# A change to a kernel

A Trainium2 kernel in raw Bass. Each change is traced through the code before it is run; then its result is given, and at the end why.

## The inputs

From the reference program:

~~~python
kernel_name = 'mk_seq_preln_d1_jaxref_r8_961147'
_drawn_inputs = setup_inputs
def setup_inputs(seed: int=0):
    np.random.seed(seed)
    _w = jnp.asarray
    def _L0_attn_setup():
        import jax, jax.numpy as jnp
        import numpy as np
        import math
        B, S, DM = (1, 256, 512)
        H, HKV, HD = (32, 8, 128)
        EPS = 1e-06
        NEG_INF = -1e+30
        def _alibi_slopes(n_heads: int) -> np.ndarray:
            start = 2 ** (-2 ** (-(math.log2(n_heads) - 3)))
            return np.array([start * start ** i for i in range(n_heads)], dtype=np.float32)
        def _rmsnorm(t, w):
            tf = t.astype(jnp.float32)
            inv = jax.lax.rsqrt(jnp.mean(tf * tf, axis=-1, keepdims=True) + EPS)
            return (tf * inv * w).astype(t.dtype)
        key = jax.random.key(seed)
        ks = jax.random.split(key, 5)
        std = 0.02
        return {'x': jax.random.normal(ks[0], (B, S, DM), dtype=jnp.float32), 'Wq': jax.random.normal(ks[1], (H * HD, DM), dtype=jnp.float32) * std, 'Wk': jax.random.normal(ks[2], (HKV * HD, DM), dtype=jnp.float32) * std, 'Wv': jax.random.normal(ks[3], (HKV * HD, DM), dtype=jnp.float32) * std, 'Wo': jax.random.normal(ks[4], (H * HD, DM), dtype=jnp.float32).T * (std / math.sqrt(2 * 32)), 'q_norm_w': jnp.ones((HD,), dtype=jnp.float32), 'k_norm_w': jnp.ones((HD,), dtype=jnp.float32)}
    _L0_attn_in = _L0_attn_setup()
    def _L0_ffn_setup():
        import jax, jax.numpy as jnp
        import numpy as np
        ALPHA = 32
        R = 16
        SCALING = ALPHA / R
        key = jax.random.key(seed)
        k1, k2, k3, k4 = jax.random.split(key, 4)
        B_, S, D = (4, 256, 512)
        H, r, O = (8, R, 512)
        x = jax.random.normal(k1, (B_, S, D), dtype=jnp.float32)
        A = jax.random.normal(k2, (H, r, D), dtype=jnp.float32) * 0.02
        Bm = jax.random.normal(k3, (H, O, r), dtype=jnp.float32) * 0.02
        Wr = jax.random.normal(k4, (H, D), dtype=jnp.float32) * 0.02
        br = jnp.zeros((H,), dtype=jnp.float32)
        return {'x': x, 'A': A, 'B': Bm, 'Wr': Wr, 'br': br}
    _L0_ffn_in = _L0_ffn_setup()
    _d = {'L0_attn_x': _L0_attn_in['x'], 'L0_attn_Wq': _L0_attn_in['Wq'], 'L0_attn_Wk': _L0_attn_in['Wk'], 'L0_attn_Wv': _L0_attn_in['Wv'], 'L0_attn_Wo': _L0_attn_in['Wo'], 'L0_attn_q_norm_w': _L0_attn_in['q_norm_w'], 'L0_attn_k_norm_w': _L0_attn_in['k_norm_w'], 'L0_ffn_A': _L0_ffn_in['A'], 'L0_ffn_B': _L0_ffn_in['B'], 'L0_ffn_Wr': _L0_ffn_in['Wr'], 'L0_ffn_br': _L0_ffn_in['br']}
    _x0 = _d['L0_attn_x']
    _d['L0_attn_x'] = jax.random.normal(jax.random.fold_in(jax.random.key(seed), 1), (2, 1024, 512), dtype=_x0.dtype)
    del _x0
    return _d
def setup_inputs(seed=0):
    import zlib
    import numpy as np
    out = dict(_drawn_inputs(seed))
    spreads = {'L0_attn_q_norm_w': (1.0, 0.6), 'L0_attn_k_norm_w': (1.0, 0.6), 'L0_ffn_br': (0.0, 0.1)}
    factors = {'L0_attn_Wq': 3.269, 'L0_attn_Wk': 3.268}
    for name, (base, spread) in spreads.items():
        noise = np.random.default_rng([zlib.crc32(name.encode()), seed]).standard_normal(out[name].shape)
        drawn = base * np.exp(spread * noise) if base else spread * noise
        out[name] = jnp.asarray(drawn.astype(out[name].dtype))
    for name, factor in factors.items():
        out[name] = (out[name] * factor).astype(out[name].dtype)
    return out
~~~

## The kernel

This version passes the check below. Parts that the changes do not touch are left out, as marked.

~~~python
import itertools
import math
from contextlib import ExitStack
import numpy as np
import concourse.bass as bass
from concourse import mybir
ALU = mybir.AluOpType
ACT = mybir.ActivationFunctionType
F32 = mybir.dt.float32
F32R = mybir.dt.float32r
P = 128
LN_EPS = 1e-5
# ... lines 13 to 19 left out
def attention_lora_block(nc, x, Wq, Wk, Wv, Wo, q_norm_w, k_norm_w, A, B, Wr, br, out):
    NB, S, DM = x.shape
    HD = q_norm_w.shape[0]
    H = Wq.shape[0] // HD
    NG = Wk.shape[0] // HD
    G = H // NG
    NE, RK, _ = A.shape
    NT = S // P
    C = DM // P
# ... lines 29 to 32 left out
    RING = 3
    LAG = RING - 1
    def q_parts(s):
        return [("q_part", s, c) for c in range(C)] + [("square_q", s)]
    def step(s, following):
        more_q = range(1, NT + 2 if following else NT)
        n = s
        turn = [("turn", "p", s - 1, j) for j in range(n)]
        value = [("values", s - 1, j) for j in range(n)]
        middle = [[turn[j + LAG], value[j]] for j in range(n - LAG)]
        last = value[max(0, n - LAG):]
        m = len(middle)
        cuts = [0, (m + 2) // 3, (2 * m + 2) // 3, m]
        part = [sum(middle[cuts[i]:cuts[i + 1]], []) for i in range(3)]
        weights = [[], [], [], []]
        if s == 0:
            weights = [[("turn", "wo", 0), ("turn", "wo", 1)], [("turn", "wo", 2)], [("turn", "wo", 3)], []]
        if following and NT - 4 <= s < NT - 2:
            weights[1] = [("turn", "wkv", s - (NT - 4))]
        if following and s == NT - 2:
            weights = [[("turn", "wq", 0)], [("turn", "wq", 1)], [("turn", "wq", 2), ("turn", "wq", 3)], []]
        plan = [("scores", s, 0)]
        plan += [("y", s - 2)] if s >= 2 else []
        plan += weights[0] + [("exp", s, 0)] + turn[:1]
        plan += [("scores", s, 1)] + turn[1:LAG] + part[0][:2] + [("exp", s, 1)] + weights[1] + part[0][2:]
        plan += [("scores", s, 2), ("invert", s, 0)] + part[1][:2] + weights[2] + [("exp", s, 2)]
        plan += [("normalise", s, 0), ("normalise", s, 1)] + part[1][2:]
        plan += [("norm_q", s + 1)] if s + 1 in more_q else []
        plan += [("scores", s, 3)] + part[2][:2] + weights[3] + [("exp", s, 3)] + part[2][2:]
        plan += [("turn", "q", s + 1)] if s + 1 in more_q else []
        q = q_parts(s + 2) if s + 2 in more_q and s + 2 < NT + 2 - (s == NT - 1) else []
        plan += q[:1] + last[:-1] + q[1:2] + [("invert", s, 1), ("normalise", s, 2), ("normalise", s, 3)] + last[-1:]
        return plan + q[2:] + ([("inv_q", s + 2)] if q else [])
    def tail(following):
        n, s = NT, NT - 1
        turn = [("turn", "p", s, j) for j in range(n)]
        value = [("values", s, j) for j in range(n)]
        pair = [[turn[j + LAG], value[j]] for j in range(n - LAG)]
        if not following:
            return [("y", NT - 2)] + turn[:LAG] + sum(pair, []) + value[n - LAG:] + [("y", NT - 1)]
        plan = [("kv", 0), ("y", NT - 2)] + turn[:LAG] + [("kv", 1)] + pair[0] + pair[1] + [("kv", 2)]
        plan += pair[2] + [("kv", 3), ("inv_k",)] + pair[3] + [("table", 0)] + pair[4] + pair[5]
        plan += value[n - 2:] + [("norm_k",)] + q_parts(NT + 1)[:2] + [("split_v",)] + q_parts(NT + 1)[2:]
        return plan + [("inv_q", NT + 1), ("turn", "k", 0), ("turn", "k", 1), ("table", 1), ("y", NT - 1), ("table", 2), ("table", 3)]
    PREPARE = ([("turn", "wkv", i) for i in range(C // 2)] + [("turn", "wq", c) for c in range(C)]
               + [("table", 0)] + [("kv", i) for i in range(NT // 2)] + [("inv_k",)] + q_parts(NT) + [("inv_q", NT)]
# ... lines 79 to 85 stand in the diff
            UNIT_X[i], n = n, n + 1
        if 0 <= i - 3 < NT:
            UNIT_LOW[i - 3], n = n, n + 1
    def signals(kind):
        return tuple(sum(x[0] == kind for x in plan) for plan in (PREPARE, GROUP, LAST_GROUP))
    q_counts = tuple(sum(x[0] == "q_part" and x[2] == C - 1 for x in plan) for plan in (PREPARE, GROUP, LAST_GROUP))
    COUNTS = {
        "turned": (3, NT, *signals("turn"), 2 * NT),
        "hi_done": (0, NT, *signals("turn"), 0),
        "lo_done": (3, NT, *signals("turn"), 2 * NT),
        "ln_stats": (0, NT, 0, 0, 0, NT), "ln_moments": (0, NT, 0, 0, 0, NT), "ln_var_eps": (0, 2, 0, 0, 0, 2),
        "ln_rstd": (0, 2, 0, 0, 0, 2), "xn_ready": (0, NT, 0, 0, 0, NT),
# ... lines 98 to 114 left out
    def batch_at(name, b):
        pro, ln, prep, grp, last, ffn = COUNTS[name]
# ... lines 117 to 121 left out
    def group_at(name, b, g):
        pro, ln, prep, grp, last, ffn = COUNTS[name]
        return batch_at(name, b) + g * grp + (ln + prep)
    def ffn_at(name, b):
        pro, ln, prep, grp, last, ffn = COUNTS[name]
        return batch_at(name, b) + (ln + prep + (NG - 1) * grp + last)
# ... lines 128 to 131 left out
    def follow(work, plan):
        for kind, *what in plan:
            if kind in work:
                work[kind](*what)
    with ExitStack() as ctx:
        def sb(name, shape, dt=F32):
# ... lines 138 to 140 left out
        def sem(name):
            return ctx.enter_context(nc.semaphore(name))
# ... lines 143 to 159 left out
        bias = sb("bias", [P, G, S])
# ... lines 161 to 166 left out
        oT_hi = sb("oT_hi", [P, G, P], F32R)
        oT_lo = sb("oT_lo", [P, G, P], F32R)
        arT = sb("arT", [P, C, P + NE])
        bT = sb("bT", [P, DM])
# ... lines 171 to 176 left out
        wq_norm = sb("wq_norm", [P, 1])
        wk_norm = sb("wk_norm", [P, 1])
        wk_scaled = sb("wk_scaled", [P, 1])
        br_row = sb("br_row", [P, NE])
        stats = sb("stats", [P, NT, 6])
        moments = sb("moments", [P, NT, 2])
        var_eps = sb("var_eps", [P, NT])
        rstd = sb("rstd", [P, NT])
# ... lines 185 to 193 left out
        f_neg_max = sb("f_neg_max", [P, NT])
        f_sum = sb("f_sum", [P, NT])
        f_inv_t = sb("f_inv_t", [P, NT])
        slots = probs[:].rearrange("p a h s -> p (a h) s")
        kv_raw = probs[:, 0, 0:2, :].rearrange("p a (t d) -> p (a t) d", d=2 * HD)
        k_norm = probs[:, 0, 2, :].rearrange("p (t d) -> p t d", d=HD)
        x_normed = slots[:, :, 0:DM]
# ... lines 201 to 209 stand in the diff
        turn_ps = [psum(f"turn_ps{i}", [P, 512]) for i in range(RING)]
        q_ps = psum("q_ps", [P, 512])
        o_ps = psum("o_ps", [P, 512])
        y_ps = psum("y_ps", [P, 512])
        sems = {name: sem(name) for name in COUNTS}
        ident_ready = sem("ident_ready")
        rel_ready = sem("rel_ready")
        tables_ready = sem("tables_ready")
        wk_scaled_ready = sem("wk_scaled_ready")
# ... lines 219 to 225 stand in the diff
        stored = sem("stored")
        block = ctx.enter_context(nc.Block())
        def run_plans(engine, run, b, with_group=False):
            def prepared(name):
                return prepare_at(name, b) + (COUNTS[name][2] - COUNTS[name][3])
            run(PREPARE, prepared, lambda name: prepare_at(name, b), *([0] if with_group else []))
            with engine.Fori(0, NG - 1) as g:
                run(GROUP, lambda name: group_at(name, b, g), lambda name: group_at(name, b, g),
                    *([g + 1] if with_group else []))
            run(LAST_GROUP, lambda name: group_at(name, b, NG - 1), lambda name: group_at(name, b, NG - 1),
                *([NG - 1] if with_group else []))
        @block.sync
        def _(sp):
            x_v = x.rearrange("b (t p) d -> b p t d", p=P)
            out_v = out.rearrange("b (t p) d -> b p t d", p=P)
# ... lines 241 to 244 left out
            def load_wqkv(g):
                sp.dma_start(wkv_raw[:, 0, :], wk_v[g]).then_inc(wkv_loaded, 16)
                sp.dma_start(wkv_raw[:, 1, :], wv_v[g]).then_inc(wkv_loaded, 16)
                sp.dma_start(wq_raw[:], wq_v[g]).then_inc(wq_loaded, 16)
            def load_wo(g):
                sp.dma_start(wo_raw[:], wo_v[g]).then_inc(wo_loaded, 16)
            wo_turned = units(GROUP)["wo", G - 1] + 1
            def load_next(b, g, following):
                sp.wait_ge(sems["turned"], group_at("turned", b, g))
# ... lines 254 to 267 stand in the diff
                with sp.Fori(0, NG - 1) as g:
# ... lines 269 to 287 stand in the diff
                act.wait_ge(sems["turned"], base + unit + 1)
                if scale is None:
                    nc.scalar.activation(target, source, ACT.Copy).then_inc(sems["hi_done"], 1)
                else:
                    nc.scalar.activation(target, source, ACT.Copy, scale=scale).then_inc(sems["hi_done"], 1)
            with act.Fori(0, NB) as b:
                base = ln_at("turned", b)
                for t in range(NT):
                    high(base, t, xnT_hi[:, :, t * P:(t + 1) * P],
                         turn_ps[t % RING][:].rearrange("p (c n) -> p c n", c=C))
                def run(plan, at, start):
                    unit_of = units(plan)
                    base = start("turned")
                    def turn(what, *which):
                        unit = unit_of[(what, *which)]
                        bank = turn_ps[unit % RING][:]
                        if what == "p":
                            high(base, unit, pT_hi[:, piece(*which) % RING, :], bank)
                        elif what == "q":
                            high(base, unit, qT_hi[:, which[0] % 2].rearrange("p h n -> p (h n)"), bank, wq_norm[:])
                        elif what == "k":
                            high(base, unit, kT_hi[:, which[0] * 512:(which[0] + 1) * 512], bank, wk_scaled[:])
                        elif what == "wkv":
                            i = which[0]
                            high(base, unit, wkvT_hi[:, 2 * i:2 * i + 2, :].rearrange("p c n -> p (c n)"), bank)
                        elif what == "wq":
                            high(base, unit, wqT_hi[:, which[0], :], bank)
                        elif what == "wo":
                            high(base, unit, woT_hi[:, which[0], :], bank)
                    def exp(s, h):
                        n = s * G + h
                        L = (s + 1) * P
                        act.wait_ge(sems["s_max"], at("s_max") + n + 1)
# ... lines 321 to 323 left out
                    def square_q(s):
                        act.wait_ge(sems["q_full"], at("q_full") + s - 1)
                        for h in range(G):
                            last = nc.scalar.activation(qn[:, h, :], q_ps[:, h * HD:(h + 1) * HD], ACT.Square,
                                                        accum_out=q_sum[:, h:h + 1])
                        last.then_inc(sems["q_squares"], 1)
                    def kv(i):
                        act.wait_ge(sems["kv_full"], start("kv_full") + i + 1)
                        for t in range(2):
                            last = nc.scalar.activation(k_norm[:, 2 * i + t, :], s_ps[:, 512 * (i % 2) + t * 2 * HD:][:, 0:HD],
                                                        ACT.Square, accum_out=k_sum[:, 2 * i + t:2 * i + t + 1])
                        last.then_inc(sems["kv_squares"], 1)
                    def split_v():
                        act.wait_ge(sems["kv_copied"], start("kv_copied") + NT // 2)
# ... lines 338 to 350 stand in the diff
                    nc.scalar.activation(f_weights[:, t, :], f_logits[:, t, :], ACT.Exp, bias=f_neg_max[:, t:t + 1],
                                         scale=-1.0, accum_out=f_sum[:, t:t + 1]).then_inc(sems["f_exp"], 1)
        @block.gpsimd
        def _(pool):
            nc.gpsimd.memset(ident[:], 0.0).then_inc(pool_step, 1)
            nc.gpsimd.iota(rel[:], [[1, S]], base=-(S - P), channel_multiplier=-1,
                           allow_small_or_imprecise_dtypes=True).then_inc(pool_step, 1)
# ... lines 358 to 364 left out
            def inverse_root(base_eps, target, eps_t, source, eps, n, name_eps, name_out):
                nc.gpsimd.tensor_tensor(eps_t, source, eps, ALU.add).then_inc(sems[name_eps], 1)
                pool.wait_ge(sems[name_eps], base_eps + 1)
                nc.gpsimd.tensor_tensor(target, eps_t, minus_half[:, 0:n], ALU.pow).then_inc(sems[name_out], 1)
            def layer_norm(at):
                half = NT // 2
                for i in range(2):
                    r = slice(i * half, (i + 1) * half)
                    pool.wait_ge(sems["ln_moments"], at("ln_moments") + half * (i + 1))
                    inverse_root(at("ln_var_eps") + i, rstd[:, r], var_eps[:, r], moments[:, r, 1], ln_eps[:], half,
                                 "ln_var_eps", "ln_rstd")
            with pool.Fori(0, NB) as b:
                layer_norm(lambda name: ln_at(name, b))
                def run(plan, at, start, g):
                    def inv_q(s):
                        n = at("q_sum_eps") + s - 2
                        pool.wait_ge(sems["q_squares"], at("q_squares") + s - 1)
                        inverse_root(n, q_inv_t[:], q_sum_eps_t[:], q_sum[:], rms_eps[:, 0:G], G, "q_sum_eps", "q_inv")
                    def inv_k():
# ... lines 384 to 386 left out
                    def normalise(s, h):
                        L = (s + 1) * P
                        if h % 2 == 0:
                            pool.wait_ge(sems["p_inv"], at("p_inv") + 2 * s + h // 2 + 1)
                        row = probs[:, s % 2, h, 0:L]
                        nc.gpsimd.tensor_tensor(row, row, p_inv_t[:, s % 2, h:h + 1].to_broadcast((P, L)),
                                                ALU.mult).then_inc(sems["p_ready"], 1)
                    def table(h):
                        if h == 0:
                            pool.wait_ge(sems["turned"], start("turned") + 1)
                        if plan is GROUP:
                            pool.wait_ge(sems["s_max"], at("s_max") + (NT - 1) * G + h + 1)
                        nc.gpsimd.tensor_tensor(bias[:, h, :], rel[:],
                                                slope_row[:, bass.ds(g * G + h, 1)].to_broadcast((P, S)),
                                                ALU.mult).then_inc(sems["bias_ready"], 1)
                    follow({"inv_q": inv_q, "inv_k": inv_k, "normalise": normalise, "table": table}, plan)
                run_plans(pool, run, b, True)
                layer_norm(lambda name: ffn_at(name, b))
        @block.vector
        def _(dve):
# ... lines 407 to 409 left out
            for h in range(H):
                last = nc.vector.memset(slope_row[:, h:h + 1], float(slopes[h]))
            last.then_inc(tables_ready, 1)
            dve.wait_ge(small_loaded, 48)
            carriers = itertools.count()
            def alone():
# ... lines 416 to 442 stand in the diff
                    nc.vector.tensor_tensor(target, source, high.bitcast(F32), ALU.subtract).then_inc(sems["lo_done"], 1)
                else:
                    nc.vector.scalar_tensor_tensor(target, source, scale, high.bitcast(F32), ALU.mult,
# ... lines 446 to 453 stand in the diff
                    cols = slice(t * P, (t + 1) * P)
                    low(base, t, xnT_lo[:, :, cols], turn_ps[t % RING][:].rearrange("p (c n) -> p c n", c=C),
                        xnT_hi[:, :, cols])
                def run(plan, at, start):
                    unit_of = units(plan)
                    base = start("hi_done")
                    def turn(what, *which):
                        unit = unit_of[(what, *which)]
                        bank = turn_ps[unit % RING][:]
                        if what == "p":
                            r = piece(*which) % RING
                            low(base, unit, pT_lo[:, r, :], bank, pT_hi[:, r, :])
                        elif what == "q":
                            flat = "p h n -> p (h n)"
                            low(base, unit, qT_lo[:, which[0] % 2].rearrange(flat), bank, qT_hi[:, which[0] % 2].rearrange(flat),
                                wq_norm[:])
                        elif what == "k":
                            cols = slice(which[0] * 512, (which[0] + 1) * 512)
                            low(base, unit, kT_lo[:, cols], bank, kT_hi[:, cols], wk_scaled[:])
                        elif what == "wkv":
                            chunks = slice(2 * which[0], 2 * which[0] + 2)
                            low(base, unit, wkvT_lo[:, chunks, :].rearrange("p c n -> p (c n)"), bank,
                                wkvT_hi[:, chunks, :].rearrange("p c n -> p (c n)"))
                        elif what == "wq":
# ... lines 478 to 484 stand in the diff
                            dve.wait_ge(sems["bias_ready"], at("bias_ready") - G + h + 1)
                        dve.wait_ge(sems["s_full"], at("s_full") + n + 1)
                        alone()
                        at_col = 512 * (h % 2) if L <= 512 else 0
                        nc.vector.tensor_tensor_reduce(
                            out=probs[:, s % 2, h, 0:L], in0=s_ps[:, at_col:at_col + L], in1=bias[:, h, S - L:S],
                            scale=-1.0, scalar=BIG, op0=ALU.add, op1=ALU.min,
                            accum_out=neg_max[:, s % 2, h:h + 1]).then_inc(sems["s_max"], 1)
                    def invert(s, i):
                        n = s * G + 2 * i + 1
                        dve.wait_ge(sems["p_exp"], at("p_exp") + n + 1)
                        nc.vector.reciprocal(p_inv_t[:, s % 2, 2 * i:2 * i + 2],
                                             p_sum[:, s % 2, 2 * i:2 * i + 2]).then_inc(sems["p_inv"], 1)
                    def norm_q(s):
                        dve.wait_ge(sems["q_inv"], at("q_inv") + s - 1)
                        nc.vector.tensor_tensor(qn[:], q_ps[:].rearrange("p (h d) -> p h d", h=G),
                                                q_inv_t[:].unsqueeze(2).to_broadcast((P, G, HD)),
                                                ALU.mult).then_inc(sems["q_normed"], 1)
                    def kv(i):
# ... lines 504 to 507 left out
                    def norm_k():
                        dve.wait_ge(sems["kv_copied"], start("kv_copied") + NT // 2)
                        dve.wait_ge(sems["k_inv"], start("k_inv") + 1)
                        nc.vector.tensor_tensor(k_norm[:], kv_raw[:, :, 0:HD],
                                                k_inv_t[:].unsqueeze(2).to_broadcast((P, NT, HD)),
                                                ALU.mult).then_inc(sems["k_normed"], 1)
                    def split_v():
# ... lines 515 to 531 stand in the diff
                def y_ready(t):
                    if t == 0:
                        dve.wait_ge(sems["y_added"], fat("y_added"))
                layer_norm(fat, y_ready)
                for i in range(NT + 4):
                    if i < NT:
                        dve.wait_ge(sems["turned"], fat("turned") + UNIT_X[i] + 1)
                        nc.vector.tensor_copy(x_turned[:, i, :], turn_ps[UNIT_X[i] % RING][:]).then_inc(sems["lo_done"], 1)
# ... lines 540 to 546 left out
                    if 0 <= i - 2 < NT:
# ... lines 548 to 551 left out
                        nc.vector.tensor_scalar(f_gates[:, t, :], f_weights[:, t, :], f_inv_t[:, t:t + 1],
                                                NE * LORA_SCALING, ALU.mult, ALU.mult).then_inc(sems["f_gate"], 1)
                        dve.wait_ge(sems["f_gate"], fat("f_gate") + t + 1)
                        nc.vector.tensor_tensor(low_gated[:, t, :].rearrange("p (h r) -> p h r", r=RK),
                                                (q_ps, o_ps)[t % 2][:, 0:P].rearrange("p (h r) -> p h r", r=RK),
                                                f_gates[:, t, :].unsqueeze(2).to_broadcast((P, NE, RK)),
                                                ALU.mult).then_inc(sems["f_low"], 1)
                    if 0 <= i - 3 < NT:
                        t = i - 3
                        dve.wait_ge(sems["turned"], fat("turned") + UNIT_LOW[t] + 1)
                        nc.vector.tensor_copy(low_turned[:, t, :], turn_ps[UNIT_LOW[t] % RING][:, 0:P]).then_inc(sems["lo_done"], 1)
                    if 0 <= i - 4 < NT:
                        t = i - 4
                        dve.wait_ge(sems["f_out"], fat("f_out") + t + 1)
                        nc.vector.tensor_tensor(y[:, t, :], y_ps[:], y[:, t, :], ALU.add).then_inc(sems["f_added"], 1)
        @block.tensor
        def _(pe):
# ... lines 569 to 577 stand in the diff
                for i, ((a_hi, a_lo), (b_hi, b_lo)) in enumerate(pairs):
                    for k, (a, m) in enumerate(((a_hi, b_hi), (a_hi, b_lo), (a_lo, b_hi))):
                        last = nc.tensor.matmul(target, a, m, start=start and i == 0 and k == 0,
# ... lines 581 to 590 stand in the diff
                    pe.wait_ge(sems["xn_ready"], ln_at("xn_ready", b) + t + 1)
                    turn(base, t, [x_normed[:, t, c * P:(c + 1) * P] for c in range(C)])
                def run(plan, at, start, g):
                    unit_of = units(plan)
                    base = start("lo_done")
                    ready = b * NG + g + 1
                    def turn_what(what, *which):
                        unit = unit_of[(what, *which)]
                        if what == "p":
                            s, j = which
                            if j == 0:
                                pe.wait_ge(sems["p_ready"], at("p_ready") + (s + 1) * G)
                            sources = [probs[:, s % 2, h, j * P:(j + 1) * P] for h in range(G)]
                        elif what == "q":
                            pe.wait_ge(sems["q_normed"], at("q_normed") + which[0])
                            sources = [qn[:, h, :] for h in range(G)]
                        elif what == "k":
                            if which[0] == 0:
                                pe.wait_ge(sems["k_normed"], start("k_normed") + 1)
                            sources = [k_norm[:, t, :] for t in range(4 * which[0], 4 * which[0] + 4)]
                        elif what == "wkv":
                            if which[0] == 0:
                                pe.wait_ge(wkv_loaded, 32 * ready)
                            sources = [wkv_raw[:, m, c * P:(c + 1) * P]
                                       for c in (2 * which[0], 2 * which[0] + 1) for m in range(2)]
                        elif what == "wq":
                            if which[0] == 0:
                                pe.wait_ge(wq_loaded, 16 * ready)
                            sources = [wq_raw[:, h, which[0] * P:(which[0] + 1) * P] for h in range(G)]
                        elif what == "wo":
                            if which[0] == 0:
                                pe.wait_ge(wo_loaded, 16 * (ready if plan is LAST_GROUP else ready - 1))
                            sources = [wo_raw[:, c, which[0] * P:(which[0] + 1) * P] for c in range(C)]
                        turn(base, unit, sources)
                    def q_part(s, c):
                        if c == 0:
                            if plan is PREPARE and s == NT:
                                pe.wait_ge(sems["lo_done"], base + unit_of["wq", C - 1] + 1)
                            elif plan is GROUP and s == NT:
                                pe.wait_ge(sems["lo_done"], base + unit_of["wq", C - 1] + 1)
                            if not (plan is PREPARE and s == NT):
                                pe.wait_ge(sems["q_normed"], at("q_normed") + s - 1)
                        tok = slice(s % NT * P, (s % NT + 1) * P)
                        last = split_product(q_ps[:], [((xnT_hi[:, c, tok], xnT_lo[:, c, tok]), (wqT_hi[:, c, :], wqT_lo[:, c, :]))],
                                             start=c == 0, stop=c == C - 1)
                        if c == C - 1:
                            last.then_inc(sems["q_full"], 1)
                    def scores(s, h):
                        L = (s + 1) * P
                        n = s * G + h
                        if h == 0 and s == 0:
                            pe.wait_ge(sems["lo_done"], base)
                        elif h == 0:
                            pe.wait_ge(sems["lo_done"], base + unit_of["q", s] + 1)
                        if L > 512:
                            pe.wait_ge(sems["s_max"], at("s_max") + n)
                        elif n >= 2:
                            pe.wait_ge(sems["s_max"], at("s_max") + n - 1)
                        for c in range(0, L, 512):
                            w = min(512, L - c)
                            at_col = 512 * (h % 2) if L <= 512 else c
                            last = split_product(s_ps[:, at_col:at_col + w],
                                                 [((qT_hi[:, s % 2, h, :], qT_lo[:, s % 2, h, :]),
                                                   (kT_hi[:, c:c + w], kT_lo[:, c:c + w]))])
                        last.then_inc(sems["s_full"], 1)
                    def kv(i):
                        if i == 0 and plan is PREPARE:
                            pe.wait_ge(sems["lo_done"], base + unit_of["wkv", C // 2 - 1] + 1)
                        elif i == 0:
                            pe.wait_ge(sems["s_max"], at("s_max") + NT * G)
                        if i >= 2:
                            pe.wait_ge(sems["kv_copied"], start("kv_copied") + i - 1)
                        for t in range(2):
                            tok = slice((2 * i + t) * P, (2 * i + t + 1) * P)
                            col = 512 * (i % 2) + t * 2 * HD
                            last = split_product(s_ps[:, col:col + 2 * HD],
                                                 [((xnT_hi[:, c, tok], xnT_lo[:, c, tok]), (wkvT_hi[:, c, :], wkvT_lo[:, c, :]))
                                                  for c in range(C)])
                        last.then_inc(sems["kv_full"], 1)
                    def values(s, j):
                        if s == 0:
                            pe.wait_ge(sems["v_lo_done"], at("v_lo_done"))
                        r = piece(s, j) % RING
                        pe.wait_ge(sems["lo_done"], base + unit_of["p", s, j] + 1)
                        last = split_product(o_ps[:], [((v_hi[:, j, :], v_lo[:, j, :]), (pT_hi[:, r, :], pT_lo[:, r, :]))],
                                             start=j == 0, stop=j == s)
                        if j == s:
                            last.then_inc(sems["o_full"], 1)
                    def y_product(s):
                        pe.wait_ge(sems["o_lo"], at("o_lo") + s + 1)
                        if s == 0:
                            pe.wait_ge(sems["lo_done"], base + unit_of["wo", G - 1] + 1)
                        else:
                            pe.wait_ge(sems["y_added"], at("y_added") + s)
# ... lines 685 to 691 left out
                for i in range(NT + 4):
                    if i < NT:
                        pe.wait_ge(sems["xn_ready"], fat("xn_ready") + i + 1)
                        turn(fat("lo_done"), UNIT_X[i], [x_normed[:, i, c * P:(c + 1) * P] for c in range(C)])
                    if 0 <= i - 1 < NT:
                        t = i - 1
                        pe.wait_ge(sems["lo_done"], fat("lo_done") + UNIT_X[t] + 1)
                        if t >= 2:
                            pe.wait_ge(sems["f_low"], fat("f_low") + t - 1)
                        for c in range(C):
                            last = nc.tensor.matmul((q_ps, o_ps)[t % 2][:, 0:P + NE], x_turned[:, t, c * P:(c + 1) * P],
                                                    arT[:, c, :], start=c == 0, stop=c == C - 1)
                        last.then_inc(sems["f_full"], 1)
# ... lines 705 to 708 left out
                    if 0 <= i - 4 < NT:
                        t = i - 4
                        pe.wait_ge(sems["lo_done"], fat("lo_done") + UNIT_LOW[t] + 1)
                        if t:
                            pe.wait_ge(sems["f_added"], fat("f_added") + t)
                        nc.tensor.matmul(y_ps[:], low_turned[:, t, :], bT[:], start=True, stop=True).then_inc(sems["f_out"], 1)
_INS = ["L0_attn_x", "L0_attn_Wq", "L0_attn_Wk", "L0_attn_Wv", "L0_attn_Wo", "L0_attn_q_norm_w", "L0_attn_k_norm_w",
        "L0_ffn_A", "L0_ffn_B", "L0_ffn_Wr", "L0_ffn_br"]
def kernel(**inputs):
# ... lines 718 to 721 left out
    for name in _INS:
        a = np.ascontiguousarray(inputs[name])
        arrays[f"in_{name}"] = a
        args.append(nc.dram_tensor(f"in_{name}", a.shape, mybir.dt.from_np(a.dtype), kind="ExternalInput").ap())
    shape = inputs["L0_attn_x"].shape
    args.append(nc.dram_tensor("out_0", shape, F32, kind="ExternalOutput").ap())
    attention_lora_block(nc, *args)
    return run_bass_kernel_spmd(nc, [arrays], core_ids=[0]).results[0]["out_0"]
~~~

## The check

Each version is built for the chip and then run in the instruction-level simulator with its race detector on. The run must end, and the outputs must be finite and agree with the reference within bounds. A version can fail by a data race, a semaphore race, a deadlock, NaN or inf, wrong values, a read of memory that it has not written, or a refusal by the build. The simulator fills memory that was never written with NaN and refuses most reads of bytes that still belong to an earlier tile. The race detector takes semaphore waits and drains, with what follows from them, as order. Queue order serves between TensorE's matmuls and transposes, except in the row-tile case below; on another engine it does not order a compute instruction's write after an earlier compute instruction's read, whatever the distance. It also counts as data races, when nothing orders them, two engines on one PSUM bank and 32-partition quadrant, reads included; two matmuls from different row tiles of one tiling mode into one bank and quadrant; and two Pool instructions in which different Q7 cores both read or both write the same 16 partitions, the cores being counted from each operand's start partition. A wait on an engine's compute instruction covers its earlier compute instructions. Most reads of SBUF or PSUM bytes last written under another tensor's name are refused, padding included.

## Change 1, to the kernel above

~~~diff
--- before.py
+++ after.py
@@ -79,7 +79,18 @@
                + [("norm_k",), ("turn", "k", 0), ("turn", "k", 1), ("split_v",), ("norm_q", NT), ("turn", "q", NT)]
                + q_parts(NT + 1) + [("inv_q", NT + 1)] + [("table", h) for h in range(1, G)])
     GROUP = sum((step(s, True) for s in range(NT)), []) + tail(True)
-    LAST_GROUP = sum((step(s, False) for s in range(NT)), []) + tail(False)
+    split = []
+    for x_ in GROUP:
+        split.append(x_)
+        if x_[0] == "scores": split.append(("max", *x_[1:]))
+        if x_[0] == "values" and x_[1] == x_[2]: split.append(("split_o", x_[1]))
+        if x_[0] == "y": split.append(("add_y", x_[1]))
+    GROUP = split
+    def own(kind, *which):
+        return not (kind in ("kv", "inv_k", "norm_k", "split_v", "table") or kind == "turn" and which[0] in ("wkv", "wq", "k")
+                    or kind in ("q_part", "square_q", "inv_q", "norm_q") and which[0] >= NT
+                    or kind == "turn" and which[0] == "q" and which[1] >= NT)
+    LAST_GROUP = [x for x in GROUP if own(*x)]
     UNIT_X, UNIT_LOW, n = {}, {}, 0
     for i in range(NT + 3):
         if i < NT:
@@ -201,9 +212,9 @@
         x_turned = slots[:, :, DM:2 * DM]
         low_gated = bias[:, 0, :].rearrange("p (t n) -> p t n", n=P)
         low_turned = bias[:, 1, :].rearrange("p (t n) -> p t n", n=P)
-        a_raw = slots[:, 0, 0:DM]
-        wr_raw = slots[0:NE, 1, 0:DM]
-        b_raw = slots[:, 2, 0:DM].rearrange("p (o h r) -> p o h r", o=C, r=RK)
+        a_raw = bias[:, 0, 0:DM]
+        wr_raw = bias[0:NE, 1, 0:DM]
+        b_raw = bias[:, 2, 0:DM].rearrange("p (h o r) -> p h o r", o=C, r=RK)
         f_logits, f_weights, f_gates = (
             bias[:, 2, i * NT * NE:(i + 1) * NT * NE].rearrange("p (t n) -> p t n", n=NE) for i in range(3))
         s_ps = psum("s_ps", [P, 1024])
@@ -219,7 +230,7 @@
         pool_step = sem("pool_step")
         small_loaded = sem("small_loaded")
         ffn_loaded = sem("ffn_loaded")
-        x_loaded = [sem(f"x_loaded{i}") for i in range(NT // 2)]
+        x_loaded = [sem(f"x_loaded{i}") for i in range(NT)]
         wkv_loaded = sem("wkv_loaded")
         wq_loaded = sem("wq_loaded")
         wo_loaded = sem("wo_loaded")
@@ -254,14 +265,10 @@
                 load_wqkv(following)
                 sp.wait_ge(sems["turned"], group_at("turned", b, g) + wo_turned)
                 load_wo(following)
-            def load_x(b):
-                for i in range(NT // 2):
-                    sp.dma_start(y[:, 2 * i:2 * i + 2, :], x_v[b, :, 2 * i:2 * i + 2, :]).then_inc(x_loaded[i], 16)
-            def store(b):
-                for t in range(NT):
-                    sp.wait_ge(sems["f_added"], ffn_at("f_added", b) + t + 1)
-                    sp.dma_start(out_v[b, :, t, :], y[:, t, :]).then_inc(stored, 16)
-            load_x(0)
+            def load_x(b, t):
+                sp.dma_start(y[:, t, :], x_v[b, :, t, :]).then_inc(x_loaded[t], 16)
+            for t in range(NT):
+                load_x(0, t)
             load_wqkv(0)
             load_wo(0)
             for b in range(NB):
@@ -269,19 +276,31 @@
                     load_next(b, g, g + 1)
                 if b < NB - 1:
                     load_next(b, NG - 1, 0)
-                store(b)
-                sp.wait_ge(stored, 16 * NT * (b + 1))
-                if b < NB - 1:
-                    load_x(b + 1)
+                for t in range(NT + 1):
+                    if t < NT:
+                        sp.wait_ge(sems["f_added"], ffn_at("f_added", b) + t + 1)
+                        sp.dma_start(out_v[b, :, t, :], y[:, t, :]).then_inc(stored, 16)
+                    if t:
+                        sp.wait_ge(stored, 16 * (NT * b + t))
+                        if b < NB - 1:
+                            load_x(b + 1, t - 1)
         @block.scalar
         def _(act):
+            act.dma_start(wk_norm[:], k_norm_w.rearrange("(p a) -> p a", a=1)).then_inc(small_loaded, 16)
+            act.dma_start(wq_norm[:], q_norm_w.rearrange("(p a) -> p a", a=1)).then_inc(small_loaded, 16)
+            act.dma_start(br_row[:], br.rearrange("(a n) -> a n", a=1).broadcast_to((P, NE))).then_inc(small_loaded, 16)
             act.dma_start(a_raw, A.rearrange("h r d -> (h r) d")).then_inc(ffn_loaded, 16)
             act.dma_start(wr_raw, Wr).then_inc(ffn_loaded, 16)
-            for o in range(C):
-                act.dma_start(b_raw[:, o], B.rearrange("h (o p) r -> o p h r", p=P)[o]).then_inc(ffn_loaded, 16)
-            act.dma_start(wq_norm[:], q_norm_w.rearrange("(p a) -> p a", a=1)).then_inc(small_loaded, 16)
-            act.dma_start(wk_norm[:], k_norm_w.rearrange("(p a) -> p a", a=1)).then_inc(small_loaded, 16)
-            act.dma_start(br_row[:], br.rearrange("(a n) -> a n", a=1).broadcast_to((P, NE))).then_inc(small_loaded, 16)
+            act.dma_start(b_raw, B.rearrange("h (p o) r -> p h o r", o=C)).then_inc(ffn_loaded, 16)
+            act.wait_ge(sems["turned"], 1)
+            nc.scalar.activation(arT[:, :, 0:P], turn_ps[0][:].rearrange("p (c n) -> p c n", c=C),
+                                 ACT.Copy).then_inc(sems["lo_done"], 1)
+            act.wait_ge(sems["turned"], 2)
+            nc.scalar.activation(arT[:, :, P:P + NE], turn_ps[1][:, 0:C * NE].rearrange("p (c n) -> p c n", c=C),
+                                 ACT.Copy).then_inc(sems["lo_done"], 1)
+            act.wait_ge(sems["turned"], 3)
+            nc.scalar.activation(bT[:].rearrange("p (n o) -> p o n", o=C), turn_ps[2][:].rearrange("p (o n) -> p o n", o=C),
+                                 ACT.Copy).then_inc(sems["lo_done"], 1)
             act.wait_ge(small_loaded, 48)
             act.wait_ge(wk_scaled_ready, 1)
             def high(base, unit, target, source, scale=None):
@@ -338,13 +357,12 @@
                         if plan is GROUP:
                             act.wait_ge(sems["o_full"], at("o_full") + NT)
                         nc.scalar.activation(v_hi[:], kv_raw[:, :, HD:2 * HD], ACT.Copy).then_inc(sems["v_hi_done"], 1)
-                    def values(s, j):
-                        if j == s:
-                            act.wait_ge(sems["o_full"], at("o_full") + s + 1)
-                            nc.scalar.activation(oT_hi[:].rearrange("p h n -> p (h n)"), o_ps[:],
-                                                 ACT.Copy).then_inc(sems["o_hi"], 1)
+                    def split_o(s):
+                        act.wait_ge(sems["o_full"], at("o_full") + s + 1)
+                        nc.scalar.activation(oT_hi[:].rearrange("p h n -> p (h n)"), o_ps[:],
+                                             ACT.Copy).then_inc(sems["o_hi"], 1)
                     follow({"turn": turn, "exp": exp, "square_q": square_q, "kv": kv, "split_v": split_v,
-                            "values": values}, plan)
+                            "split_o": split_o}, plan)
                 run_plans(act, run, b)
                 for t in range(NT):
                     act.wait_ge(sems["f_max"], ffn_at("f_max", b) + t + 1)
@@ -416,27 +434,29 @@
                 nc.vector.memset(scratch[:, next(carriers) % CARRIERS, :], 0.0)
             nc.vector.tensor_scalar(wk_scaled[:], wk_norm[:], math.sqrt(HD), None, ALU.mult).then_inc(wk_scaled_ready, 1)
             dve.wait_ge(wk_scaled_ready, 1)
-            dve.wait_ge(sems["turned"], 1)
-            nc.vector.tensor_copy(arT[:, :, 0:P], turn_ps[0][:].rearrange("p (c n) -> p c n", c=C)).then_inc(sems["lo_done"], 1)
-            dve.wait_ge(sems["turned"], 2)
-            nc.vector.tensor_copy(arT[:, :, P:P + NE], turn_ps[1][:, 0:C * NE].rearrange("p (c n) -> p c n", c=C)).then_inc(sems["lo_done"], 1)
-            dve.wait_ge(sems["turned"], 3)
-            nc.vector.tensor_copy(bT[:], turn_ps[2][:]).then_inc(sems["lo_done"], 1)
             def layer_norm(at, ready):
                 half = NT // 2
-                for i in range(2):
-                    for t in range(i * half, (i + 1) * half):
+                def statistics(tiles):
+                    for t in tiles:
                         ready(t)
                         nc.vector.bn_stats(stats[:, t, :], y[:, t, :]).then_inc(sems["ln_stats"], 1)
-                    for t in range(i * half, (i + 1) * half):
+                def mean_variance(tiles):
+                    for t in tiles:
                         dve.wait_ge(sems["ln_stats"], at("ln_stats") + t + 1)
                         alone()
                         nc.vector.bn_aggr(moments[:, t, :], stats[:, t, :]).then_inc(sems["ln_moments"], 1)
-                for t in range(NT):
-                    if t % half == 0:
-                        dve.wait_ge(sems["ln_rstd"], at("ln_rstd") + t // half + 1)
-                    nc.vector.tensor_scalar(x_normed[:, t, :], y[:, t, :], moments[:, t, 0:1], rstd[:, t:t + 1],
-                                            ALU.subtract, ALU.mult).then_inc(sems["xn_ready"], 1)
+                def normalise(tiles):
+                    dve.wait_ge(sems["ln_rstd"], at("ln_rstd") + tiles[0] // half + 1)
+                    for t in tiles:
+                        nc.vector.tensor_scalar(x_normed[:, t, :], y[:, t, :], moments[:, t, 0:1], rstd[:, t:t + 1],
+                                                ALU.subtract, ALU.mult).then_inc(sems["xn_ready"], 1)
+                first, second = range(half), range(half, NT)
+                statistics(first)
+                mean_variance(first)
+                statistics(second)
+                normalise(first)
+                mean_variance(second)
+                normalise(second)
             def low(base, unit, target, source, high, scale=None):
                 dve.wait_ge(sems["hi_done"], base + unit + 1)
                 if scale is None:
@@ -446,8 +466,7 @@
                                                    ALU.subtract).then_inc(sems["lo_done"], 1)
             with dve.Fori(0, NB) as b:
                 def x_ready(t):
-                    if t % 2 == 0:
-                        dve.wait_ge(x_loaded[t // 2], b * 16 + 16)
+                    dve.wait_ge(x_loaded[t], b * 16 + 16)
                 layer_norm(lambda name: ln_at(name, b), x_ready)
                 base = ln_at("hi_done", b)
                 for t in range(NT):
@@ -478,7 +497,7 @@
                             low(base, unit, wqT_lo[:, which[0], :], bank, wqT_hi[:, which[0], :])
                         elif what == "wo":
                             low(base, unit, woT_lo[:, which[0], :], bank, woT_hi[:, which[0], :])
-                    def scores(s, h):
+                    def score_max(s, h):
                         n = s * G + h
                         L = (s + 1) * P
                         if s == 0:
@@ -515,17 +534,16 @@
                         dve.wait_ge(sems["v_hi_done"], start("v_hi_done") + 1)
                         nc.vector.tensor_tensor(v_lo[:], kv_raw[:, :, HD:2 * HD], v_hi[:].bitcast(F32),
                                                 ALU.subtract).then_inc(sems["v_lo_done"], 1)
-                    def values(s, j):
-                        if j == s:
-                            dve.wait_ge(sems["o_hi"], at("o_hi") + s + 1)
-                            nc.vector.tensor_tensor(oT_lo[:].rearrange("p h n -> p (h n)"), o_ps[:],
-                                                    oT_hi[:].rearrange("p h n -> p (h n)").bitcast(F32),
-                                                    ALU.subtract).then_inc(sems["o_lo"], 1)
+                    def split_o(s):
+                        dve.wait_ge(sems["o_hi"], at("o_hi") + s + 1)
+                        nc.vector.tensor_tensor(oT_lo[:].rearrange("p h n -> p (h n)"), o_ps[:],
+                                                oT_hi[:].rearrange("p h n -> p (h n)").bitcast(F32),
+                                                ALU.subtract).then_inc(sems["o_lo"], 1)
                     def add_y(s):
                         dve.wait_ge(sems["y_full"], at("y_full") + s + 1)
                         nc.vector.tensor_tensor(y[:, s, :], y_ps[:], y[:, s, :], ALU.add).then_inc(sems["y_added"], 1)
-                    follow({"turn": turn, "scores": scores, "invert": invert, "norm_q": norm_q, "kv": kv, "norm_k": norm_k,
-                            "split_v": split_v, "values": values, "y": add_y}, plan)
+                    follow({"turn": turn, "max": score_max, "invert": invert, "norm_q": norm_q, "kv": kv, "norm_k": norm_k,
+                            "split_v": split_v, "split_o": split_o, "add_y": add_y}, plan)
                 run_plans(dve, run, b)
                 def fat(name):
                     return ffn_at(name, b)
@@ -569,9 +587,9 @@
             def turn(base, unit, sources, start_free=None):
                 if base is not None:
                     pe.wait_ge(sems["lo_done"], base + max(0, unit - RING + 1))
-                width = sources[0].shape[0]
+                width, rows = sources[0].shape[0], math.prod(sources[0].shape[1:])
                 for i, source in enumerate(sources):
-                    last = nc.tensor.transpose(turn_ps[unit % RING][0:source.shape[1], i * width:(i + 1) * width],
+                    last = nc.tensor.transpose(turn_ps[unit % RING][0:rows, i * width:(i + 1) * width],
                                                source, ident[0:width, 0:width])
                 last.then_inc(sems["turned"], 1)
             def split_product(target, pairs, start=True, stop=True):
@@ -581,10 +599,10 @@
                                                 stop=stop and i == len(pairs) - 1 and k == 2)
                 return last
             pe.wait_ge(ident_ready, 1)
-            pe.wait_ge(ffn_loaded, 16 * (2 + C))
+            pe.wait_ge(ffn_loaded, 48)
             turn(None, 0, [a_raw[:, c * P:(c + 1) * P] for c in range(C)])
             turn(None, 1, [wr_raw[:, c * P:(c + 1) * P] for c in range(C)])
-            turn(None, 2, [b_raw[:, o].rearrange("p h r -> p (h r)") for o in range(C)])
+            turn(None, 2, [b_raw[:, :, o, :] for o in range(C)])
             with pe.Fori(0, NB) as b:
                 base = ln_at("lo_done", b)
                 for t in range(NT):
~~~

### Trace

1. The diff, hunk by hunk.
 - Plans: `GROUP` gets "max", "split_o" and "add_y" items after their producers, and `LAST_GROUP` becomes `GROUP` filtered by `own`.
 - Views: `a_raw`, `wr_raw`, `b_raw` move from `slots` (probs) to `bias` rows 0, 1, 2, and b_raw's layout becomes (h o r).
 - `x_loaded`: NT semaphores instead of NT // 2.
 - sync: per-tile `load_x`, with stores and next-batch loads interleaved on `stored`.
 - scalar: small loads come first, one DMA for B, and three PSUM copies into arT and bT incrementing `lo_done`.
 - scalar and vector: handlers `split_o`, `score_max`, `add_y`.
 - vector: the setup copies and their `turned` waits go, and `layer_norm` is reordered.
 - tensor: `turn` takes 3-D sources, and `ffn_loaded` is waited at 48.

 Sizes: NB=2, S=1024, NT=8, DM=512, C=4, H=32, NG=8, G=4, NE=8, RK=16.

2. Does `own` give the old last-group order? `step(s, True)` adds only wkv and wq turns and q work for s of at least NT, and `own` removes each of these. wo at s=0 stays. `tail(True)` without kv, table, norm_k, split_v, q and k items leaves y(6), turns p 0 and 1, pairs 0 to 5, values 6 and 7, y(7). That is what `tail(False)` returns, so turn numbering and banks keep their values. The new kinds stand directly behind their producers, so each engine's followed order is unchanged. `signals("turn")` counts the same items. The COUNTS entries from "bias_ready" on are left out and are not judged.

3. Do the raw weights in `bias` get overwritten early? The first writer of bias is `table`, and its h=0 waits `start("turned") + 1`. In batch 0 that start is at least 3+8=11, and the three setup turns are `turned` 1 to 3. Pool program order places tables 1 to 3 after that wait. a_raw, wr_raw and b_raw have therefore been read by then.

4. The removed DVE waits on `turned` 1, 2, 3 also kept x_normed (probs) from overwriting a_raw. With a_raw in bias, nothing in probs is live at the first `x_normed` write. The arT and bT copies moved to ACT, which waits `turned` 1, 2, 3 itself.

5. Is B right? The source "h (p o) r" puts B[h, 4p+o, r] at b_raw[p, h, o, r]. The turn for o gives turn_ps[2][(h r), o*128+p], with rows = 8*16 = 128. The copy writes bT[hr, 4n+o], which is column O=4n+o. The values match `low_turned`'s (h r) rows. The transpose source has steps 64 and 1 within one partition, dim 0 alone carries partitions, and the operand is fp32. The Trainium skill states no objection to later free dims. Any builder shape rule is not visible.

6. `lo_done` now has two incrementing engines. ACT makes it 3. PE's first layer-norm turns wait 3+0, 3+0, 3+0, then 4. DVE's first `low` waits `hi_done` at 1, which comes from an ACT instruction behind the three copies, and a wait on an engine's compute instruction covers its earlier compute instructions. DVE's increment 4 is thus ordered after ACT's 3, and no wait at 1 to 3 can be met by DVE. PE's later read of arT and bT follows the same wait.

7. Counts at start: ffn_loaded gets 3 DMAs of 16 = 48, equal to the wait. small_loaded gets 3 of 16 = 48, equal to its waits. Each waits for the whole sum, so mixing among the three does no harm. ACT issues all six before waiting on `turned`, so PE can proceed and no cycle arises.

8. layer_norm: Pool's first half needs `ln_moments` 4, and DVE has issued aggr 0 to 3 before it waits `ln_rstd` 1. The second half needs 8, and `mean_variance(second)` precedes the second wait. `y_ready(0)` still comes first among the reads of y, and each `x_ready(t)` waits its own semaphore at b*16+16. Both orders proceed without a cycle.

9. Sync's store loop, b=0. t=0: wait f_added 1, store tile 0 (+16 on `stored`). t=1: wait f_added 2, store tile 1 (+16 on the same semaphore), then `sp.wait_ge(stored, 16 * (NT * b + t))` = 16, then `load_x(1, 0)` writes y tile 0. Can 16 be reached without store 0 done? Store 0 and store 1 are both outstanding. The Trainium skill's DMA page says each DMA's 16 steps come from engines finishing independently, and a wait for one DMA's count can pass on a later DMA's early steps when both share a semaphore. Eight steps from each make 16 with half of tile 0 unread.

10. Does something else order the two stores? Store 1 waits only `f_added` 2, a DVE instruction that does not depend on store 0. Both are issued from sync, and that page says completion is not FIFO per issuing engine. Nothing closes it. At t=2 the wait is 32 with 48 possible, and at t=7 it is 112 with 128 possible. Only t=8 waits for the full 128, with nothing newer in flight. Batch 1 repeats the waits from 16*(8+1) with the same mixture.

11. The old code issued eight stores and waited `16 * NT * (b + 1)`, the whole sum, so it could not be met by a mixture. The new wait can be met by different increments. The first event is the ambiguous wait itself.

12. Remaining: PSUM reads of turn_ps by ACT precede PE's reuse through `lo_done` 3. The renamed DVE handlers keep their waits. `split_o` on both engines keeps `o_full` and `o_hi`.

13. Forecast: the startup moves and the plans close. The `stored` wait at t=1 is open on every schedule, because store 1 is always issued before it and shares the semaphore with store 0. A semaphore race is expected first. The unseen builder rule for the 3-D transpose source is a lesser doubt.

Verdict before the run: it fails with a semaphore race (chance of passing: 8 in 100).

### Result

The version was refused by the build.

~~~text
AssertionError: matmul: the stationary operand (lhsT) lowers to [[4096, 128], [64, 8], [1, 16]], which must be a [K, M] pattern with exactly one free dimension (got 3 dims including the partition dim); slice or rearrange lhsT so its free dims merge (the compiler back end: "RHS AP can only have one free dimension")
  line 746, in kernel: attention_lora_block(nc, *args)
  line 585, in attention_lora_block: @block.tensor
  line 605, in _: turn(None, 2, [b_raw[:, :, o, :] for o in range(C)])
  line 592, in turn: last = nc.tensor.transpose(turn_ps[unit % RING][0:rows, i * width:(i + 1) * width],
~~~

## Trying a fix

The message refuses the stationary operand of `turn(None, 2, ...)`: `[[4096, 128], [64, 8], [1, 16]]`. Change 1 stores B as (h o r), so `b_raw[:, :, o, :]` steps 64 over h and 1 over r; 8 runs of 16 cannot merge. The old (o h r) slice merged into 128. A repair that keeps these transposes must supply each o as one free dimension of 128 columns. Reordering on ACT into bias row 3, after `ffn_loaded` 48 and announced by a semaphore, keeps the single DMA and bT's layout; four DMAs would undo that. Row 3 is free until `table(3)`, which follows the setup turns. Step 9's separate fault, hidden by this refusal, is mended too: `stored` at 16 can be filled by stores 0 and 1 together, so each tile gets its own semaphore.

~~~diff
--- before.py
+++ after.py
@@ -216,4 +216,5 @@
         wr_raw = bias[0:NE, 1, 0:DM]
         b_raw = bias[:, 2, 0:DM].rearrange("p (h o r) -> p h o r", o=C, r=RK)
+        b_cols = bias[:, 3, 0:DM].rearrange("p (o h r) -> p o h r", o=C, r=RK)
         f_logits, f_weights, f_gates = (
             bias[:, 2, i * NT * NE:(i + 1) * NT * NE].rearrange("p (t n) -> p t n", n=NE) for i in range(3))
@@ -235,5 +236,6 @@
         wq_loaded = sem("wq_loaded")
         wo_loaded = sem("wo_loaded")
-        stored = sem("stored")
+        stored = [sem(f"stored{t}") for t in range(NT)]
+        b_ordered = sem("b_ordered")
         block = ctx.enter_context(nc.Block())
         def run_plans(engine, run, b, with_group=False):
@@ -280,7 +282,7 @@
                     if t < NT:
                         sp.wait_ge(sems["f_added"], ffn_at("f_added", b) + t + 1)
-                        sp.dma_start(out_v[b, :, t, :], y[:, t, :]).then_inc(stored, 16)
+                        sp.dma_start(out_v[b, :, t, :], y[:, t, :]).then_inc(stored[t], 16)
                     if t:
-                        sp.wait_ge(stored, 16 * (NT * b + t))
+                        sp.wait_ge(stored[t - 1], 16 * (b + 1))
                         if b < NB - 1:
                             load_x(b + 1, t - 1)
@@ -293,4 +295,8 @@
             act.dma_start(wr_raw, Wr).then_inc(ffn_loaded, 16)
             act.dma_start(b_raw, B.rearrange("h (p o) r -> p h o r", o=C)).then_inc(ffn_loaded, 16)
+            act.wait_ge(ffn_loaded, 48)
+            for o in range(C):
+                last = nc.scalar.activation(b_cols[:, o], b_raw[:, :, o, :], ACT.Copy)
+            last.then_inc(b_ordered, 1)
             act.wait_ge(sems["turned"], 1)
             nc.scalar.activation(arT[:, :, 0:P], turn_ps[0][:].rearrange("p (c n) -> p c n", c=C),
@@ -603,5 +609,6 @@
             turn(None, 0, [a_raw[:, c * P:(c + 1) * P] for c in range(C)])
             turn(None, 1, [wr_raw[:, c * P:(c + 1) * P] for c in range(C)])
-            turn(None, 2, [b_raw[:, :, o, :] for o in range(C)])
+            pe.wait_ge(b_ordered, 1)
+            turn(None, 2, [b_cols[:, o].rearrange("p h r -> p (h r)") for o in range(C)])
             with pe.Fori(0, NB) as b:
                 base = ln_at("lo_done", b)
~~~

Each transpose source is now 128 adjacent columns, one free dimension, and the wait on `b_ordered` covers all four copies. ACT issues every DMA before it waits, so no cycle arises. A wait on `stored[t - 1]` counts only that tile's stores, so no newer store can fill it. The patch adds eight semaphores net. Remaining doubts are a left-out use of `stored` and a further fault that the refusal hid, likely in left-out counts; neither looks heavy. Chance of passing: 83 in 100.

The patched version passed the check.

The run bears out the layout cause and the cure: the build accepts the reordered slices, and the check ends clean, though the patched version was not run on a chip. The per-tile `stored` semaphores are not proven alone, since no run had the shared one with the build fault gone. B keeps its single DMA; the direct path from that DMA to the transpose is given up for four ACT copies. Four DMAs into an (o h r) view would be another place to mend.

## Why change 1 failed

The deciding rule comes from the build's message: `nc.tensor.transpose` passes its source as the stationary operand, which must lower to exactly one free dimension. Before the change o stood outermost, so `b_raw[:, o].rearrange("p h r -> p (h r)")` was a run of adjacent elements, and that layout kept the operand within the rule. The shared `stored` has no part in this refusal.

On a chip. The build refuses this version, so no program exists and nothing reaches a chip.

The trace in hindsight. Step 5 had the place and the right steps, 64 and 1, and then set the shape aside: "Any builder shape rule is not visible." Step 13 kept that rule only as "a lesser doubt", and its claim that the startup moves close is false, since the new source of `turn(None, 2, ...)` is one of them. The printed code held the warning: the old turn merged its source with `rearrange("p h r -> p (h r)")`, every other printed transpose source has one free dim, and the diff had to add `math.prod(sources[0].shape[1:])` to take a source that could not merge.

Steps 9 to 11 describe a real weakness by the Trainium skill's DMA page. The increments of store t are ordered neither after the wait nor after the increments of store t-1 that the wait means to count. The patched version gives each tile its own semaphore, so at each wait only that tile's store can fill the count. Whether the detector would have reported the shared one was not run. Step 13 erred in expecting the semaphore race first, as a build refusal precedes any simulated event.

To carry over. When a change re-lays out a buffer that feeds a transpose or the stationary side of a matmul, write out the source's [step, count] pairs and check that its free dims merge into one.
